# A change to a kernel

A Trainium2 kernel in raw Bass. Each change is traced through the code before it is run; then its result is given, and at the end why.

## The inputs

From the reference program:

~~~python
kernel_name = 'mk_xattn_ffn_d1_seqx_r8_ae4e09'
~~~

The reference program's inputs, by name, type and shape:

~~~text
x: float32 [8, 128, 128]
ctx_1024: float32 [8, 128, 128]
L0_xattn_wq: float32 [128, 128]
L0_xattn_bq: float32 [128]
L0_xattn_wk: float32 [128, 128]
L0_xattn_bk: float32 [128]
L0_xattn_wv: float32 [128, 128]
L0_xattn_bv: float32 [128]
L0_xattn_wo: float32 [128, 128]
L0_xattn_bo: float32 [128]
L0_ffn_norm_scale: float32 [128]
L0_ffn_gate_w: float32 [32, 128]
L0_ffn_gate_b: float32 [32]
L0_ffn_w1: float32 [32, 256, 128]
L0_ffn_b1: float32 [32, 256]
L0_ffn_w2: float32 [32, 128, 128]
L0_ffn_b2: float32 [32, 128]
~~~

## The kernel

This version passes the check below. Parts that the changes do not touch are left out, as marked.

~~~python
from contextlib import ExitStack
import numpy as np
import concourse.bass as bass
from concourse import mybir
F32 = mybir.dt.float32
BF16 = mybir.dt.bfloat16
I32 = mybir.dt.int32
U32 = mybir.dt.uint32
ALU = mybir.AluOpType
ACT = mybir.ActivationFunctionType
AX = mybir.AxisListType
P = 128
B = 8
D = 128
H = 16
DK = D // H
G = 4
HP = H // 2
E = 32
# ... lines 20 to 36 stand in the diff
    p = np.arange(P)
    c[:, C_ID:C_ID + P] = np.eye(P)
    c[:, C_TRI:C_TRI + P] = p[:, None] < p[None, :]
    c[:, C_IOTA:C_IOTA + E] = np.arange(E)
    c[:, C_BASE:C_BASE + E] = TOK * np.arange(E)
# ... lines 42 to 52 stand in the diff
    def sem(name):
        return ctx.enter_context(nc.semaphore(name))
# ... lines 55 to 61 stand in the diff
        yT_all = sb("yT_all", [P, B, P])
        yc = sb("yc", [P, 2, 2, P])
# ... lines 64 to 67 left out
        sc_sb = sb("sc_sb", [P, D])
        gate_sb = sb("gate_sb", [P, E])
# ... lines 70 to 81 stand in the diff
        small_rows = sb("small_rows", [P, NB], BF16)
        tri_bf = sb("tri_bf", [P, P], BF16)
        id_bf = sb("id_bf", [P, P], BF16)
        sel = sb("sel", [P, HP, P], BF16)
# ... lines 86 to 92 stand in the diff
        ve1 = sb("ve1", [P, B])
# ... lines 94 to 96 left out
        parts = sb("parts", [P, 2, H, 8, DK], BF16)
        res = sb("res", [P, 2, H, DK])
        qk_sb = sb("qk_sb", [P, 2, 2, HP, P], BF16)
        v_ext = sb("v_ext", [P, 2, H, 32])
# ... lines 101 to 105 left out
        pT = sb("pT", [P, 2, 2, HP // 2, P])
# ... lines 107 to 123 left out
        rows = sb("rows", [P, 2, K, ROW])
# ... lines 125 to 127 left out
        top_all = sb("top_all", [P, B, K])
        ew = sb("ew", [P, B, K])
        sw = sb("sw", [P, B])
        rsw = sb("rsw", [P, B])
        w_all = sb("w_all", [P, B, K])
        hot = sb("hot", [P, K, E])
        m_bf = sb("m_bf", [P, E], BF16)
        m_sum = sb("m_sum", [P, E], BF16)
# ... lines 136 to 160 stand in the diff
        glu = sb("glu", [P, 2, 2, FF])
        lin = sb("lin", [P, 2, 2, FF])
        sg = sb("sg", [P, 2, 2, FF])
        gs = sb("gs", [P, 2, 2, FF])
        hid = sb("hid", [P, 2, 2, FF])
        hidT = sb("hidT", [P, 2, 2, P])
        y_sb = sb("y_sb", [P, U, 2, D])
        dest = sb("dest", [P, U, 2], U32)
# ... lines 169 to 175 stand in the diff
        bank = [scores[0][:, 0:512], scores[0][:, 512:1024], scores[1][:, 0:512], scores[1][:, 512:1024]]
        bank += [ctx.enter_context(nc.psum_tensor(f"bank{i}", [P, 512], F32))[:, :] for i in range(4, 8)]
# ... lines 178 to 181 left out
        cst_ld = sem("cst_ld")
        sbias_ld = sem("sbias_ld")
        wqkv_ld = sem("wqkv_ld")
        ln_ld = sem("ln_ld")
# ... lines 186 to 192 stand in the diff
        rows_zero = sem("rows_zero")
# ... lines 194 to 200 left out
        xbo_done = sem("xbo_done")
# ... lines 202 to 213 stand in the diff
        kpart_done = sem("kpart_done")
# ... lines 215 to 243 left out
        ve2_done = sem("ve2_done")
# ... lines 245 to 251 stand in the diff
        g_done = sem("g_done")
# ... lines 253 to 275 left out
        cnt_mm = sem("cnt_mm")
        plan_step = sem("plan_step")
        diag_done = sem("diag_done")
        plan_mm = sem("plan_mm")
        tab_done = sem("tab_done")
        inv_done = sem("inv_done")
        aside_done = sem("aside_done")
        xt_ld = [sem(f"xt_ld{i}") for i in range(U)]
        xtT_mm = sem("xtT_mm")
# ... lines 285 to 293 left out
        y_mm = sem("y_mm")
        ysb_done = sem("ysb_done")
        dest_done = sem("dest_done")
        code_done = sem("code_done")
# ... lines 298 to 315 left out
        def pair_steps(fn, engine):
            for i in range(U):
                fn(0, i, True, True, i >= 2, i >= 3)
            for i in range(U):
                fn(1, i, True, True, True, True)
            with engine.Fori(2, PAIRS // U - 1) as n:
                for i in range(U):
                    fn(n, i, True, True, True, True)
            for i in range(U):
                fn(PAIRS // U - 1, i, i < U - 1, True, True, True)
            for i in range(3):
                fn(PAIRS // U, i, False, False, i < 2, True)
        def from_slot(n, i, q):
            return not isinstance(n, int) or U * n + i >= q
        def table(engine, kind, row, start, count, top):
            _, vals = nc.values_load_multi_w_load_instructions(
                tab[0:1, row, bass.ds(start, count)], engines=(kind,), min_val=0, max_val=top,
                skip_runtime_bounds_check_because="the plan clamps the expert to E-1 and the row to the expert's")
            return list(vals)
# ... lines 335 to 347 left out
        def _(sp):
            sp.dma_start(sb_row[:, :], small_b).then_inc(sbias_ld, 16)
            x_rows = x.rearrange("(b p) d -> p b d", p=P)
            ctx_rows = ctxT.rearrange("i (b t) -> i b t", b=B)
            sp.dma_start(x_sb[:, 0:4, :], x_rows[:, 0:4]).then_inc(x_ld[0], 16)
            sp.dma_start(x_sb[:, 4:8, :], x_rows[:, 4:8]).then_inc(x_ld[1], 16)
            sp.dma_start(cst[:, :], consts).then_inc(cst_ld, 16)
            sp.dma_start(wkv_sb[:, :], wkvT).then_inc(wqkv_ld, 16)
            sp.dma_start(wq_sb[:, :], wqT).then_inc(wqkv_ld, 16)
            sp.dma_start(cT_all[:, 0:2, :], ctx_rows[:, 0:2]).then_inc(c_ld[0], 16)
            sp.wait_ge(ssplit, 5)
            sp.wait_ge(rows_zero, 1)
            sp.dma_start(small_rows[0:3, :], sb_part[0:1, :, :]).then_inc(sbias_out, 16)
            sp.dma_start(cT_all[:, 2:8, :], ctx_rows[:, 2:8]).then_inc(c_ld[1], 16)
# ... lines 362 to 370 stand in the diff
                sp.dma_start(yc[:, r % 2, 0, :], yT_all[:, r, :]).then_inc(yc_ld[r % 2], 16)
                sp.dma_start(yc[:, r % 2, 1, :], cT_all[:, r, :]).then_inc(yc_ld[r % 2], 16)
            def count_sent(r):
                sp.wait_ge(sent[r % 2], 16 * K * (r // 2 + 1))
# ... lines 375 to 377 left out
            for b in range(B):
                if b in (5, 6):
                    sp.wait_ge(proj_mm, b - 1)
# ... lines 381 to 413 stand in the diff
            for b in order:
                src = returned[0:K * TOK, :].rearrange("(k b p) d -> b p k d", k=K, p=P)
                sp.dma_start(fin[:, b, :, :], src[b]).then_inc(fin_ld[b], 16)
            for b in (2, 3, 4, 0, 1, 5, 6, 7):
                sp.wait_ge(acc_done[b], K)
                sp.dma_start(out[b * P:(b + 1) * P, :], acc[:, b, :]).then_inc(out_st, 16)
# ... lines 420 to 426 stand in the diff
            pool.memset(mx_part[:, :, :], 0.0).then_inc(pool_set, 1)
            pool.memset(rows[:, :, :, :], 0.0).then_inc(pool_set, 1)
# ... lines 429 to 435 stand in the diff
                pool.wait_ge(ve1_done, h + 1)
# ... lines 437 to 439 left out
            pool.wait_ge(x_ld[1], 16)
# ... lines 441 to 446 stand in the diff
                        out=routed, out_offset=bass.IndirectOffsetOnAxis(ap=pos[:, par, k:k + 1], axis=0),
                        in_=rows[:, par, k, :], in_offset=None).then_inc(sent[par], 16)
            def step(n, par, a, b, c, p):
                t = 2 * n + par
                if c:
                    pool.wait_ge(sent_rows[par], n)
                    pool.sem_inc(pool_turn, 1)
                    code = cst[:, bass.ds(C_CODE + K * (t - 2), K)]
                    pool.tensor_copy(rows[:, par, :, D], code).then_inc(code_set, 1)
                    pool.wait_ge(rank_mm, t - 1)
                    pool.tensor_tensor(m_sum[:, :], m_sum[:, :], m_bf[:, :], ALU.add).then_inc(msum_done, 1)
# ... lines 458 to 468 left out
            def pstep(n, i, xin, work, mid, end):
                if end:
                    q, buf = U * n + i, (i + 1) % U
                    pool.wait_ge(ysb_done, q - 2)
                    pool.wait_ge(dest_done, q - 2)
                    pool.sem_inc(pool_turn, 1)
                    for h in range(2):
                        pool.indirect_dma_start(
                            out=returned,
                            out_offset=bass.IndirectOffsetOnAxis(ap=dest[:, buf, h:h + 1], axis=0),
                            in_=y_sb[:, buf, h, :], in_offset=None).then_inc(back[buf], 16)
# ... lines 480 to 495 left out
        def _(act):
            act.dma_start(bo_sb[:, :], bo.to_broadcast([P, D])).then_inc(ln_ld, 16)
            act.dma_start(sc_sb[:, :], scale.to_broadcast([P, D])).then_inc(ln_ld, 16)
            act.dma_start(gb_sb[:, :], gate_b.to_broadcast([P, E])).then_inc(ln_ld, 16)
            def copy(dst, src):
                return act.activation(dst, src, ACT.Copy)
            for h in range(2):
                act.wait_ge(yT_mm, h + 1)
                copy(yT_all[:, 4 * h:4 * h + 4, :], bank[h]).then_inc(yT_done, 1)
            def project_out(r, par):
# ... lines 506 to 512 stand in the diff
                act.wait_ge(st_mm[half], t)
                act.activation(pT[:, half, :, :, :], scores[half][:, :].rearrange("p (j i s) -> p j i s", j=2, i=HP // 2),
                               ACT.Exp, scale=float(DK) ** -0.5).then_inc(exp_done[half], 1)
            def step(n, par, a, b, c, p):
                t = 2 * n + par
                if b:
                    act.wait_ge(m_turn_mm, t)
                    copy(mT_sb[:, :], m_turned).then_inc(mT_done, 1)
                if a:
                    act.wait_ge(k_mm, t + 1)
                    copy(qk_sb[:, par, 1, :, :], turned[0].rearrange("p (i s) -> p i s", i=HP)).then_inc(k_done, 1)
# ... lines 524 to 542 left out
            def pstep(n, i, xin, work, mid, end):
                q, par = U * n + i, i % 2
                if xin:
                    act.wait_ge(xtT_mm, q + 2)
                    copy(xtT[:, 1 - par, :, :], bank[5 - par][:, 0:2 * P]).then_inc(xtT_done, 1)
                if mid:
                    act.wait_ge(hidT_mm, q - 1)
                    copy(hidT[:, par, :, :], bank[6 + par][:, 0:2 * P]).then_inc(hidT_done, 1)
                if end:
                    buf = (i + 1) % U
                    act.wait_ge(y_mm, q - 2)
                    if from_slot(n, i, U + 3):
                        act.wait_ge(back[buf], 32 * (n if i == U - 1 else n - 1))
                    copy(y_sb[:, buf, :, :], bank[3 - par][:, 0:2 * D]).then_inc(ysb_done, 1)
                if work:
                    act.wait_ge(glu_done, q + 1)
                    act.activation(sg[:, par, :, :], glu[:, par, :, :], ACT.Sigmoid, scale=ALPHA).then_inc(sg_done, 1)
# ... lines 560 to 563 left out
            for b in range(ACT_ROWS):
                act.wait_ge(fin_ld[b], 16)
                for k in range(K):
                    ins = act.activation(weighed_sb[:, b, k, :], fin[:, b, k, :], ACT.Copy, scale=w_all[:, b, k:k + 1])
                ins.then_inc(weighed, 1)
        @block.tensor
        def _(pe):
# ... lines 571 to 576 left out
            for b in range(B):
                if b % 4 == 0:
                    pe.wait_ge(y_done, b + 4)
                ins = pe.transpose(bank[b // 4][:, (b % 4) * P:(b % 4 + 1) * P], y_all[:, b, :], ident)
# ... lines 581 to 592 left out
            def turn_parts(par_bank, which):
                for i in range(HP):
                    src = parts[:, which, 2 * i:2 * i + 2, :, :].rearrange("p h s d -> p (h s d)")
                    ins = pe.transpose(turned[par_bank][:, i * P:(i + 1) * P], src, id_bf[:, :])
# ... lines 597 to 599 left out
            def scores_half(half, par):
                for l in range(HP // 2):
                    for jj in range(2):
                        i = HP // 2 * half + l
                        ins = pe.matmul(scores[half][:, 512 * jj + P * l:512 * jj + P * l + P],
                                        split_head(par, 0, i, jj), split_head(par, 1, i, jj), start=True, stop=True)
                ins.then_inc(s_mm[half], 1)
            def shifted_half(half, par):
                for l in range(HP // 2):
                    for jj in range(2):
                        i = HP // 2 * half + l
                        dst = scores[half][:, 512 * jj + P * l:512 * jj + P * l + P]
                        pe.matmul(dst, sel[64 * jj:64 * jj + 64, i, :], mT_sb[64 * jj:64 * jj + 64, :],
                                  start=True, stop=False)
                        ins = pe.matmul(dst, split_head(par, 1, i, jj), split_head(par, 0, i, jj),
                                        start=False, stop=True)
                ins.then_inc(st_mm[half], 1)
            def weigh_values(half, par):
                for g in range(2 * half, 2 * half + 2):
                    for j in range(G):
                        h = G * g + j
                        ins = pe.matmul(bank[7][32 * j:32 * j + 32, g * P:(g + 1) * P], v_ext[:, par, h, :],
                                        pT[:, half, h % 2, h // 2 - HP // 2 * half, :], start=True, stop=True)
                return ins
            def step(n, par, a, b, c, p):
# ... lines 625 to 686 left out
                if b:
# ... lines 688 to 690 left out
                    for g in range(G):
                        ins = pe.transpose(bank[4][:, g * P:(g + 1) * P], oT[:, g, :], ident)
# ... lines 693 to 710 left out
            pe.wait_ge(const_set, 6)
# ... lines 712 to 781 stand in the diff
                dve.tensor_copy(dst[:, 0, :], src).then_inc(done, 1)
                dve.wait_ge(done, 1)
                dve.tensor_tensor(mid[:, 0, :], src, dst[:, 0, :], ALU.subtract).then_inc(done, 1)
                dve.wait_ge(done, 2)
                dve.tensor_copy(dst[:, 1, :], mid[:, 0, :]).then_inc(done, 1)
                dve.wait_ge(done, 3)
                dve.tensor_tensor(mid[:, 1, :], mid[:, 0, :], dst[:, 1, :], ALU.subtract).then_inc(done, 1)
                dve.wait_ge(done, 4)
                dve.tensor_copy(dst[:, 2, :], mid[:, 1, :]).then_inc(done, 1)
            dve.memset(ones_bf[:, :], 1.0).then_inc(const_set, 1)
            dve.memset(three_bf[:, :], 0.0).then_inc(three_set, 1)
# ... lines 793 to 806 left out
            for b in range(B):
                dve.wait_ge(rs1_done, b // 4 + 1)
                dve.tensor_scalar(y_all[:, b, :], x_sb[:, b, :], mv1[:, b, 0:1], rs1[:, b:b + 1],
                                  ALU.subtract, ALU.mult).then_inc(y_done, 1)
            dve.wait_ge(cst_ld, 16)
            dve.tensor_copy(id_bf[:, :], ident).then_inc(const_set, 1)
            dve.tensor_copy(tri_bf[:, :], cst[:, C_TRI:C_TRI + P]).then_inc(const_set, 1)
            dve.tensor_scalar(sel[:, :, :], cst[:, C_IOTA:C_IOTA + HP, None].to_broadcast([P, HP, P]),
                              cst[:, C_PAIR:C_PAIR + 1], None, ALU.is_equal).then_inc(const_set, 1)
            dve.memset(ones_f[:, :], 1.0).then_inc(const_set, 1)
            dve.memset(ones_e[:, :], 1.0).then_inc(const_set, 1)
# ... lines 818 to 824 stand in the diff
            def third_part(which, second, slots, done):
                dve.tensor_tensor(parts[:, which, :, slots, :], res[:, which, :, None, :].to_broadcast([P, H, 2, DK]),
                                  parts[:, which, :, second, :], ALU.subtract).then_inc(done, 1)
            def row_max(half):
                return dve.tensor_reduce(mx[:, :, HP // 2 * half:HP // 2 * (half + 1)],
                                         scores[half][:, :].rearrange("p (j i t) -> p j i t", j=2, i=HP // 2),
                                         AX.X, ALU.max).then_inc(max_done, 1)
            def step(n, par, a, b, c, p):
# ... lines 833 to 865 left out
                if c:
                    dve.bn_stats(st2[:, :], x2[:, bass.ds(t - 2, 1), :]).then_inc(st2_done, 1)
                    dve.wait_ge(st2_done, t - 1)
                if a:
                    dve.wait_ge(p2_done, 2 * t + 2)
                    third_part(0, slice(3, 5), slice(6, 8), qpart_done)
                if c:
                    dve.bn_aggr(mv2[:, :], st2[:, :]).then_inc(mv2_done, 1)
                    dve.wait_ge(mv2_done, t - 1)
                    dve.tensor_scalar(ve2[:, :], mv2[:, 1:2], 1.0 + EPS, EPS * EPS, ALU.mult, ALU.add).then_inc(ve2_done, 1)
                    dve.scalar_tensor_tensor(out=tmp[:, :], in0=x2[:, bass.ds(t - 2, 1), :], scalar=mv2[:, 0:1],
                                             in1=sc_sb[:, :], op0=ALU.subtract, op1=ALU.mult).then_inc(tmp_done, 1)
# ... lines 878 to 891 stand in the diff
                    dve.wait_ge(g_done, t - 1)
# ... lines 893 to 895 left out
                    dve.tensor_copy(top_all[:, bass.ds(t - 2, 1), :], top[:, 0:K]).then_inc(keep_done, 1)
                    dve.max_index(topi[:, :], top[:, :], g_sb[:, :]).then_inc(topi_done, 1)
                    dve.wait_ge(topi_done, t - 1)
                    dve.tensor_tensor(hot[:, :, :], cst[:, None, C_IOTA:C_IOTA + E].to_broadcast([P, K, E]),
                                      topi[:, 0:K, None].to_broadcast([P, K, E]), ALU.is_equal).then_inc(hot_done, 1)
# ... lines 901 to 924 left out
                if c:
                    dve.wait_ge(plhot_done, t - 1)
                    with nc.allow_low_precision(reason="row numbers below 2**15 are exact"):
                        dve.tensor_reduce(pos[:, par, :], pl_hot[:, :, :], AX.X, ALU.add).then_inc(pos_done, 1)
                if b:
                    dve.wait_ge(rden_done, t)
                    dve.tensor_tensor(on[:, :].rearrange("p (h d) -> p h d", h=H), o16[:, :, 0:DK],
                                      rden[:, :, :].to_broadcast([P, H, DK]), ALU.mult).then_inc(on_done, 1)
            steps(step, dve)
            dve.wait_ge(keep_done, B)
# ... lines 935 to 987 stand in the diff
                if end:
                    buf = (i + 1) % U
                    if from_slot(n, i, U + 3):
                        dve.wait_ge(back[buf], 32 * (n if i == U - 1 else n - 1))
                    dve.wait_ge(code_done, q - 2)
                    dve.sem_inc(dve_turn, 1)
# ... lines 994 to 1000 stand in the diff
                    dve.tensor_scalar(glu[:, par, :, :], hb[:, :, 0:FF], LIMIT, None, ALU.min).then_inc(glu_done, 1)
                    dve.tensor_scalar(lin[:, par, :, :], hb[:, :, FF:2 * FF], LIMIT, -LIMIT, ALU.min,
                                      ALU.max).then_inc(lin_done, 1)
                    dve.wait_ge(sg_done, q + 1)
                    dve.tensor_tensor(gs[:, par, :, :], glu[:, par, :, :], sg[:, par, :, :], ALU.mult).then_inc(gs_done, 1)
                    dve.wait_ge(gs_done, q + 1)
                    if from_slot(n, i, 2):
                        dve.wait_ge(hidT_mm, q - 1)
                    dve.scalar_tensor_tensor(out=hid[:, par, :, :], in0=lin[:, par, :, :], scalar=1.0,
                                             in1=gs[:, par, :, :], op0=ALU.add, op1=ALU.mult).then_inc(hid_done, 1)
# ... lines 1011 to 1027 left out
            dve.tensor_tensor(c3[:, :], mv3[:, :, 0], rs3[:, :], ALU.mult).then_inc(a3_done, 1)
            dve.wait_ge(a3_done, 2)
            for b in range(B):
                dve.tensor_scalar(xr[:, b, :], x2[:, b, :], a3[:, b:b + 1], c3[:, b:b + 1],
                                  ALU.mult, ALU.subtract).then_inc(xr_done, 1)
            for bs in ([2, 3], [4, 5], [6, 7]):
                weighted_sum(dve, bs)
def kernel(x, ctx_1024, L0_xattn_wq, L0_xattn_bq, L0_xattn_wk, L0_xattn_bk, L0_xattn_wv, L0_xattn_bv,
           L0_xattn_wo, L0_xattn_bo, L0_ffn_norm_scale, L0_ffn_gate_w, L0_ffn_gate_b, L0_ffn_w1, L0_ffn_b1,
           L0_ffn_w2, L0_ffn_b2):
# ... lines 1038 to 1045 stand in the diff
        "wqT": np.asarray(L0_xattn_wq).T,
        "wkvT": np.concatenate([np.asarray(L0_xattn_wk).T, np.asarray(L0_xattn_wv).T], axis=1),
        "small_b": np.concatenate([np.asarray(v) for v in (L0_xattn_bq, L0_xattn_bk, L0_xattn_bv)]).reshape(1, NB),
# ... lines 1049 to 1057 stand in the diff
    nc = bacc.Bacc("TRN2", target_bir_lowering=False, num_devices=1)
    args = {k: nc.dram_tensor(f"in_{k}", v.shape, mybir.dt.from_np(v.dtype), kind="ExternalInput").ap()
            for k, v in arrays.items()}
    out = nc.dram_tensor("out_0", (TOK, D), F32, kind="ExternalOutput").ap()
    build(nc, out=out, **args)
    r = run_bass_kernel_spmd(nc, [{f"in_{k}": v for k, v in arrays.items()}], core_ids=[0])
    return r.results[0]["out_0"].reshape(B, P, D)
~~~

## The check

Each version is built for the chip and then run in the instruction-level simulator with its race detector on. The run must end, and the outputs must be finite and agree with the reference within bounds. A version can fail by a data race, a semaphore race, a deadlock, NaN or inf, wrong values, a read of memory that it has not written, or a refusal by the build. The simulator fills memory that was never written with NaN and refuses most reads of bytes that still belong to an earlier tile.

## Change 1, to the kernel above

~~~diff
--- before.py
+++ after.py
@@ -20,17 +20,22 @@
 K = 4
 FF = 128
 TOK = B * P
-TILES = 64
+C = 64
+FIRST = E // 2
+UNITS = 64
+TILES = FIRST + UNITS // 2
 PAIRS = TILES // 2
+WB = 8
 ACT_ROWS = 2
 U = 4
 ROW = D + 4
 LIMIT = 7.0
+ROUND = 3.0 * 2.0 ** 22
 ALPHA = 1.702
 EPS = 1e-5
-C_ID, C_TRI, C_IOTA, C_BASE, C_CODE, C_P, C_DUMMY, C_STEP = 0, 128, 256, 288, 320, 352, 353, 417
-C_PAIR = C_STEP + B
-C_END = C_PAIR + 1
+C_ID, C_TRI, C_IOTA, C_BASE, C_CODE, C_P, C_DUMMY = 0, 128, 256, 288, 320, 352, 353
+C_PAIR = C_DUMMY + UNITS // 2
+C_NEXT, C_HALF, C_PART, C_END = C_PAIR + 1, C_PAIR + 2, C_PAIR + 3, C_PAIR + 4
 NB = 3 * D
 def shape_constants():
     c = np.zeros((P, C_END), np.float32)
@@ -42,11 +47,17 @@
     b, k = np.meshgrid(np.arange(B), np.arange(K), indexing="ij")
     c[:, C_CODE:C_CODE + B * K] = (k * TOK + b * P).reshape(-1)[None, :] + p[:, None]
     c[:, C_P] = p
-    c[:, C_DUMMY:C_DUMMY + TILES] = K * TOK + P * np.arange(TILES)[None, :] + p[:, None]
-    c[:, C_STEP:C_STEP + B] = P * np.arange(B)
+    c[:, C_DUMMY:C_DUMMY + UNITS // 2] = K * TOK + P * np.arange(FIRST, TILES)[None, :] + p[:, None]
+    c[:, C_NEXT] = p + 1
+    c[:, C_HALF] = p % C
+    c[:, C_PART] = np.where(p < 3 * E, p % E, -1)
     c[:, C_PAIR] = np.where(p % 64 < 24, p % 8, -1)
     return c
-def build(nc, x, ctxT, wqT, wkvT, small_b, woT, bo, scale, gateT, gate_b, w1T, w2T, b12, consts, out):
+def blank_rows():
+    r = np.zeros((C, E, ROW), np.float32)
+    r[:, :, D] = K * TOK + C * np.arange(E)[None, :] + np.arange(C)[:, None]
+    return r
+def build(nc, x, ctxT, wqT, wkvT, small_b, woT, bo, scale, gateT, gate_b, w12T, b12, blank, consts, out):
     ctx = ExitStack()
     def sb(name, shape, dt=F32):
         return ctx.enter_context(nc.sbuf_tensor(name, shape, dt))
@@ -55,7 +66,6 @@
     with ctx:
         routed = nc.dram_tensor("routed", (E * TOK, ROW), F32, kind="Internal").ap()
         returned = nc.dram_tensor("returned", (K * TOK + TILES * P, D), F32, kind="Internal").ap()
-        bias_d = nc.dram_tensor("bias_parts", (3, P * 96), BF16, kind="Internal").ap()
         x_sb = sb("x_sb", [P, B, D])
         xbo = sb("xbo", [P, B, D])
         cT_all = sb("cT_all", [P, B, P])
@@ -70,12 +80,14 @@
         gb_sb = sb("gb_sb", [P, E])
         g_sb = sb("g_sb", [P, E])
         cst = sb("cst", [P, C_END])
-        w1_sb = sb("w1_sb", [P, E, 2 * FF])
-        w2_sb = sb("w2_sb", [P, E, D])
-        b_sb = sb("b_sb", [P, 96])
-        b_res = sb("b_res", [P, 2, 96])
-        b_part = sb("b_part", [P, 3, 96], BF16)
-        bias_rows = sb("bias_rows", [P, P * 96], BF16)
+        w12_sb = sb("w12_sb", [P, E, 2 * FF + D])
+        wb = sb("wb", [P, WB, 2, 2 * FF + D])
+        b_sb = sb("b_sb", [3 * E, 2 * FF + D])
+        b_res = sb("b_res", [3 * E, 2, 2 * FF + D])
+        b_part = sb("b_part", [3 * E, 3, 2 * FF + D], BF16)
+        bias_tab = sb("bias_tab", [P, 2 * FF + D], BF16)
+        oh_first = sb("oh_first", [P, E], BF16)
+        oh_unit = sb("oh_unit", [P, UNITS], BF16)
         sb_row = sb("sb_row", [1, NB])
         sb_res = sb("sb_res", [1, 2, NB])
         sb_part = sb("sb_part", [1, 3, NB], BF16)
@@ -86,7 +98,6 @@
         ones_bf = sb("ones_bf", [P, P], BF16)
         three_bf = sb("three_bf", [P, P], BF16)
         ones_f = sb("ones_f", [P, P])
-        zeros = sb("zeros", [P, ROW])
         ident = cst[:, C_ID:C_ID + P]
         st1 = sb("st1", [P, B, 6])
         mv1 = sb("mv1", [P, B, 2])
@@ -136,25 +147,26 @@
         place = sb("place", [P, E])
         pl_hot = sb("pl_hot", [P, K, E])
         pos = sb("pos", [P, 2, K], U32)
-        cnt = sb("cnt", [TILES, E])
-        over = sb("over", [TILES, E, B])
-        nt = sb("nt", [TILES, E])
-        ones_e = sb("ones_e", [TILES, E])
-        incl = sb("incl", [TILES, E])
-        excl = sb("excl", [TILES, E])
-        past = sb("past", [TILES, E])
-        plan = sb("plan", [TILES, 4])
-        ecol = sb("ecol", [TILES, 1])
-        e_hot = sb("e_hot", [TILES, E])
-        junk = sb("junk", [TILES, 2, E])
-        base_i = sb("base_i", [TILES, 1])
-        cnt_i = sb("cnt_i", [TILES, 1])
-        a_i = sb("a_i", [TILES, 1])
-        m_i = sb("m_i", [TILES, 1])
-        r0_i = sb("r0_i", [TILES, 1])
-        diag = sb("diag", [TILES, 4, TILES])
-        tab = sb("tab", [1, 2, TILES], I32)
-        inv = sb("inv", [P, 3, TILES])
+        cnt = sb("cnt", [UNITS, E])
+        share = sb("share", [UNITS, E])
+        whole = sb("whole", [UNITS, E])
+        nt = sb("nt", [UNITS, E])
+        ones_e = sb("ones_e", [UNITS, E])
+        incl = sb("incl", [UNITS, E])
+        excl = sb("excl", [UNITS, E])
+        past = sb("past", [UNITS, E])
+        plan = sb("plan", [UNITS, 4])
+        ecol = sb("ecol", [UNITS, 1])
+        e_hot = sb("e_hot", [UNITS, E])
+        junk = sb("junk", [UNITS, 2, E])
+        base_i = sb("base_i", [UNITS, 1])
+        cnt_i = sb("cnt_i", [UNITS, 1])
+        a_i = sb("a_i", [UNITS, 1])
+        m_i = sb("m_i", [UNITS, 1])
+        r0_i = sb("r0_i", [UNITS, 1])
+        diag = sb("diag", [UNITS, 4, UNITS])
+        tab = sb("tab", [1, 2, UNITS], I32)
+        inv = sb("inv", [P, 3, UNITS // 2])
         aside = sb("aside", [P, TILES])
         xt = sb("xt", [P, U, 2, ROW])
         xtT = sb("xtT", [P, 2, 2, P])
@@ -169,7 +181,7 @@
         dest_all = sb("dest_all", [P, TILES], U32)
         fin = sb("fin", [P, B, K, D])
         acc = y_all
-        weighed_sb = sb("weighed_sb", [P, ACT_ROWS, K, D])
+        weighed_sb = pT[:, 0:ACT_ROWS, 0, :, :]
         half_sum = yT_all[:, 0:2 * ACT_ROWS, :].rearrange("p (b k) d -> p b k d", b=ACT_ROWS)
         part_sum = cT_all[:, 0:ACT_ROWS, :]
         scores = [ctx.enter_context(nc.psum_tensor(f"scores{i}", [P, 1024], F32)) for i in range(2)]
@@ -186,7 +198,6 @@
         wo_ld = sem("wo_ld")
         ffw_ld = sem("ffw_ld")
         bias_ld = sem("bias_ld")
-        zero_set = sem("zero_set")
         filled = sem("filled")
         const_set = sem("const_set")
         three_set = sem("three_set")
@@ -202,12 +213,12 @@
         ssplit = sem("ssplit")
         sbias_out = sem("sbias_out")
         bsplit = sem("bsplit")
-        bias_out = sem("bias_out")
+        btab_set = sem("btab_set")
+        wb_ld = [sem(f"wb_ld{i}") for i in range(WB)]
         y_done = sem("y_done")
         yT_mm = sem("yT_mm")
         yT_done = sem("yT_done")
         proj_mm = sem("proj_mm")
-        p1_done = sem("p1_done")
         v_done = sem("v_done")
         r1_done = sem("r1_done")
         p2_done = sem("p2_done")
@@ -245,7 +256,6 @@
         rs2_done = sem("rs2_done")
         tmp_done = sem("tmp_done")
         code_set = sem("code_set")
-        t_done = sem("t_done")
         tT_mm = sem("tT_mm")
         tT_done = sem("tT_done")
         gate_mm = sem("gate_mm")
@@ -362,9 +372,7 @@
             sp.dma_start(wo_sb[:, :], woT).then_inc(wo_ld, 16)
             sp.dma_start(gate_sb[:, :], gateT).then_inc(wo_ld, 16)
             sp.dma_start(b_sb[:, :], b12).then_inc(bias_ld, 16)
-            sp.wait_ge(zero_set, 1)
-            sp.dma_start(routed.rearrange("(e r) c -> r e c", e=E)[0:P],
-                         zeros[:, None, :].to_broadcast([P, E, ROW])).then_inc(filled, 16)
+            sp.dma_start(routed.rearrange("(e r) c -> r e c", e=E)[0:C], blank).then_inc(filled, 16)
             sp.wait_ge(c_ld[1], 16)
             sp.wait_ge(yT_done, 2)
             def load_row(r):
@@ -381,33 +389,38 @@
                     load_row(b)
                     count_sent(b - 5)
                 e0, e1 = b * E // B, (b + 1) * E // B
-                sp.dma_start(w1_sb[:, e0:e1, :], w1T[:, e0:e1, :]).then_inc(ffw_ld, 16)
-                sp.dma_start(w2_sb[:, e0:e1, :], w2T[:, e0:e1, :]).then_inc(ffw_ld, 16)
-                if b == 3:
-                    sp.wait_ge(bsplit, 5)
-                    sp.dma_start(bias_d[:, 0:P * 64].rearrange("r (p c) -> p r c", p=P), b_part[:, :, 0:64]).then_inc(bias_out, 16)
-                    sp.dma_start(bias_d[:, P * 64:].rearrange("r (p c) -> p r c", p=P), b_part[:, :, 64:96]).then_inc(bias_out, 16)
-                if b == B - 1:
-                    sp.wait_ge(bias_out, 32)
-                    sp.wait_ge(rows_zero, 2)
-                    sp.dma_start(bias_rows[0:3, :], bias_d).then_inc(bias_out, 16)
+                sp.dma_start(w12_sb[:, e0:e1, :], w12T[:, e0:e1, :]).then_inc(ffw_ld, 16)
             for r in range(2, B - 2):
                 count_sent(r)
-            sp.wait_ge(tab_done, 1)
             for par in range(2):
                 sp.wait_ge(sent[par], 16 * K * (B // 2))
-            def load_pairs(n, again):
-                for i in range(U):
-                    if i % 2 == 0:
-                        r = table(sp, mybir.EngineType.SP, 1, 2 * U * n + 2 * i, 4, E * TOK - P)
-                    if again:
-                        sp.wait_ge(xtT_mm, U * n + i - U + 1)
-                        sp.wait_ge(code_done, U * n + i - U + 1)
-                    for h in range(2):
-                        sp.dma_start(xt[:, i, h, :], routed[bass.ds(r[2 * (i % 2) + h], P), :]).then_inc(xt_ld[i], 16)
-            load_pairs(0, False)
-            with sp.Fori(1, PAIRS // U) as n:
-                load_pairs(n, True)
+            def room(q):
+                if q >= U:
+                    sp.wait_ge(xtT_mm, q - U + 1)
+                    sp.wait_ge(code_done, q - U + 1)
+            def load_unit(q, h, half, row):
+                sp.dma_start(xt[C * half:C * half + C, q % U, h, :], routed[row, :]).then_inc(xt_ld[q % U], 16)
+            for q in range(FIRST // 2):
+                room(q)
+                for h in range(2):
+                    for half in range(2):
+                        e = 2 * (2 * q + h) + half
+                        load_unit(q, h, half, slice(e * TOK, e * TOK + C))
+            sp.wait_ge(tab_done, 1)
+            for q in range(FIRST // 2, PAIRS):
+                t = 2 * q - FIRST
+                if t % 4 == 0:
+                    rows_a = table(sp, mybir.EngineType.SP, 1, t, 4, E * TOK - C)
+                    rows_b = table(sp, mybir.EngineType.SP, 1, UNITS // 2 + t, 4, E * TOK - C)
+                    second = table(sp, mybir.EngineType.SP, 0, UNITS // 2 + t, 4, E - 1)
+                room(q)
+                for h in range(2):
+                    load_unit(q, h, 0, bass.ds(rows_a[t % 4 + h], C))
+                    load_unit(q, h, 1, bass.ds(rows_b[t % 4 + h], C))
+                if q >= FIRST // 2 + WB:
+                    sp.wait_ge(y_mm, q - WB + 1)
+                for h in range(2):
+                    sp.dma_start(wb[:, q % WB, h, :], w12T[:, bass.ds(second[t % 4 + h], 1), :]).then_inc(wb_ld[q % WB], 16)
             for i in range(U):
                 sp.wait_ge(back[i], 32 * (PAIRS // U))
             order = (2, 0, 3, 1, 4, 5, 6, 7)
@@ -420,7 +433,6 @@
             sp.wait_ge(out_st, 16 * B)
         @block.gpsimd
         def _(pool):
-            pool.memset(zeros[:, :], 0.0).then_inc(zero_set, 1)
             pool.memset(small_rows[:, :], 0.0).then_inc(rows_zero, 1)
             pool.memset(half_neg[:, :], -0.5).then_inc(pool_set, 1)
             pool.memset(v_ext[:, :, :, :], 0.0).then_inc(pool_set, 1)
@@ -429,7 +441,6 @@
             pool.memset(m_sum[:, :], 0.0).then_inc(msum_done, 1)
             for par in range(2):
                 pool.sem_inc(sent_rows[par], 1)
-            pool.memset(bias_rows[:, :], 0.0).then_inc(rows_zero, 1)
             pool.wait_ge(pool_set, 4)
             pool.memset(v_ext[:, :, :, DK:DK + 1], 1.0).then_inc(pool_set, 1)
             for h in range(2):
@@ -441,6 +452,26 @@
             pool.wait_ge(ln_ld, 48)
             pool.tensor_tensor(xbo[:, :, :], x_sb[:, :, :], bo_sb[:, None, :].to_broadcast([P, B, D]),
                                ALU.add).then_inc(xbo_done, 1)
+            pool.memset(bias_tab[:, :], 0.0).then_inc(btab_set, 1)
+            pool.memset(aside[:, 0:FIRST], 0.0).then_inc(btab_set, 1)
+            pool.wait_ge(cst_ld, 16)
+            pool.tensor_scalar(oh_first[:, :], cst[:, C_IOTA:C_IOTA + E], cst[:, C_PART:C_PART + 1], None,
+                               ALU.is_equal).then_inc(btab_set, 1)
+            pool.wait_ge(bias_ld, 16)
+            pool.tensor_copy(b_part[:, 0, :], b_sb[:, :]).then_inc(bsplit, 1)
+            pool.wait_ge(bsplit, 1)
+            pool.tensor_tensor(b_res[:, 0, :], b_sb[:, :], b_part[:, 0, :], ALU.subtract).then_inc(bsplit, 1)
+            pool.wait_ge(bsplit, 2)
+            pool.tensor_copy(b_part[:, 1, :], b_res[:, 0, :]).then_inc(bsplit, 1)
+            pool.wait_ge(bsplit, 3)
+            pool.tensor_tensor(b_res[:, 1, :], b_res[:, 0, :], b_part[:, 1, :], ALU.subtract).then_inc(bsplit, 1)
+            pool.wait_ge(bsplit, 4)
+            pool.tensor_copy(b_part[:, 2, :], b_res[:, 1, :]).then_inc(bsplit, 1)
+            pool.wait_ge(bsplit, 5)
+            pool.wait_ge(btab_set, 3)
+            for j in range(3):
+                pool.tensor_copy(bias_tab[E * j:E * (j + 1), :], b_part[E * j:E * (j + 1), j, :]).then_inc(btab_set, 1)
+                pool.wait_ge(btab_set, 4 + j)
             def scatter(par, ks):
                 for k in ks:
                     pool.indirect_dma_start(
@@ -506,7 +537,7 @@
                 act.wait_ge(proj_mm, r + 1)
                 kq = bank[6][:, 0:2 * D].rearrange("p (i h d) -> p i h d", i=2, h=H)
                 copy(parts[:, 1, :, 0:7:3, :], kq[:, 1, :, None, :].to_broadcast([P, H, 3, DK]))
-                copy(parts[:, 0, :, 0:3, :], kq[:, 0, :, None, :].to_broadcast([P, H, 3, DK])).then_inc(p1_done, 1)
+                copy(parts[:, 0, :, 0:3, :], kq[:, 0, :, None, :].to_broadcast([P, H, 3, DK]))
                 copy(v_ext[:, par, :, 0:DK],
                      bank[6][:, 2 * D:3 * D].rearrange("p (h d) -> p h d", h=H)).then_inc(v_done, 1)
             def exp_half(half, t):
@@ -712,70 +743,76 @@
             steps(step, pe)
             pe.wait_ge(msum_done, B + 1)
             pe.wait_ge(place_done, B)
-            pe.matmul(bank[7][0:TILES, 0:E], ones_bf[:, 0:TILES], m_sum[:, :], start=True, stop=True).then_inc(cnt_mm, 1)
+            pe.matmul(bank[7][0:UNITS, 0:E], ones_bf[:, 0:UNITS], m_sum[:, :], start=True, stop=True).then_inc(cnt_mm, 1)
             pe.wait_ge(plan_step, 1)
             busy(9)
             pe.wait_ge(diag_done, 1)
-            pe.matmul(bank[6][:, 0:4 * TILES], ones_f[0:TILES, :], diag[:, :, :], start=True, stop=True).then_inc(plan_mm, 1)
-            def turn_rows(n, i):
-                pe.wait_ge(xt_ld[i], 32 * n + 32)
+            pe.matmul(bank[6][:, 0:4 * UNITS], ones_f[0:UNITS, :], diag[:, :, :], start=True, stop=True).then_inc(plan_mm, 1)
+            def turn_rows(q):
+                pe.wait_ge(xt_ld[q % U], 64 * (q // U + 1))
                 for h in range(2):
-                    ins = pe.transpose(bank[4 + i % 2][:, h * P:(h + 1) * P], xt[:, i, h, 0:D], ident)
+                    ins = pe.transpose(bank[4 + q % 2][:, h * P:(h + 1) * P], xt[:, q % U, h, 0:D], ident)
                 ins.then_inc(xtT_mm, 1)
+            def layer(dst, q, h, src, cols, first):
+                t = 2 * q + h
+                for half in range(2):
+                    rows = slice(C * half, C * half + C)
+                    if q < FIRST // 2:
+                        e = 2 * t + half
+                        hot_col, w = oh_first[:, e:e + 1], w12_sb[:, e, cols]
+                    else:
+                        u = t - FIRST + half * UNITS // 2
+                        hot_col = oh_unit[:, u:u + 1]
+                        w = wb[:, q % WB, h, cols] if half else w12_sb[:, bass.ds(first, 1), cols]
+                    pe.matmul(dst[rows, :], hot_col.to_broadcast([P, C]), bias_tab[:, cols], start=True, stop=False)
+                    ins = pe.matmul(dst[rows, :], src[:, rows], w, start=False, stop=True)
+                return ins
             ex = {}
-            def pstep(n, i, xin, work, mid, end):
-                q, par = U * n + i, i % 2
-                def turn_next():
-                    if from_slot(n, i, 1):
+            def pstep(q):
+                par = q % 2
+                if q < PAIRS - 1:
+                    if q >= 1:
                         pe.wait_ge(xtT_done, q)
-                    turn_rows(n if i < U - 1 else n + 1, (i + 1) % U)
-                if xin and from_slot(n, i, 1):
-                    turn_next()
-                if i % 2 == 0:
-                    if work:
-                        ex["h"] = table(pe, mybir.EngineType.PE, 0, 2 * U * n + 2 * i, 4, E - 1)
-                    if end:
-                        ex["y"] = table(pe, mybir.EngineType.PE, 0, 2 * U * n + 2 * i - 6,
-                                        2 if isinstance(n, int) and q == PAIRS + 2 else 4, E - 1)
-                elif end and not from_slot(n, i, 4):
-                    ex["y"] = [None, None] + table(pe, mybir.EngineType.PE, 0, 0, 2, E - 1)
-                if work:
+                    turn_rows(q + 1)
+                if q < PAIRS:
+                    t = 2 * q - FIRST
+                    if t >= 0 and t % 4 == 0:
+                        ex["h"] = table(pe, mybir.EngineType.PE, 0, t, 4, E - 1)
+                    if q >= FIRST // 2:
+                        pe.wait_ge(wb_ld[q % WB], 32 * ((q - FIRST // 2) // WB + 1))
                     pe.wait_ge(xtT_done, q + 1)
-                    if from_slot(n, i, 2):
+                    if q >= 2:
                         pe.wait_ge(lin_done, q - 1)
                     for h in range(2):
-                        e = ex["h"][2 * par + h]
                         dst = bank[par][:, h * 2 * FF:(h + 1) * 2 * FF]
-                        pe.matmul(dst, three_bf[:, :], bias_rows[:, bass.ds(e * (2 * FF), 2 * FF)],
-                                  start=True, stop=False)
-                        ins = pe.matmul(dst, xtT[:, par, h, :], w1_sb[:, bass.ds(e, 1), :],
-                                        start=False, stop=True)
+                        ins = layer(dst, q, h, xtT[:, par, h, :], slice(0, 2 * FF), ex["h"][t % 4 + h] if t >= 0 else None)
                     ins.then_inc(h_mm, 1)
-                if mid:
+                if 2 <= q < PAIRS + 2:
+                    if q == 2:
+                        pe.wait_ge(tab_done, 1)
+                        pe.wait_ge(inv_done, 5)
                     pe.wait_ge(hid_done, q - 1)
-                    if from_slot(n, i, 4):
+                    if q >= 4:
                         pe.wait_ge(hidT_done, q - 3)
                     for h in range(2):
                         ins = pe.transpose(bank[6 + par][:, h * P:(h + 1) * P], hid[:, par, h, :], ident)
                     ins.then_inc(hidT_mm, 1)
-                if end:
+                if q >= 3:
+                    t = 2 * (q - 3) - FIRST
+                    if t >= 0 and t % 4 == 0:
+                        ex["y"] = table(pe, mybir.EngineType.PE, 0, t, 4, E - 1)
                     pe.wait_ge(hidT_done, q - 2)
                     for h in range(2):
-                        e = ex["y"][2 * par + h]
                         dst = bank[3 - par][:, h * D:(h + 1) * D]
-                        pe.matmul(dst, three_bf[:, :], bias_rows[:, bass.ds(e * D + E * 2 * FF, D)],
-                                  start=True, stop=False)
-                        ins = pe.matmul(dst, hidT[:, 1 - par, h, :], w2_sb[:, bass.ds(e, 1), :],
-                                        start=False, stop=True)
+                        ins = layer(dst, q - 3, h, hidT[:, 1 - par, h, :], slice(2 * FF, 2 * FF + D),
+                                    ex["y"][t % 4 + h] if t >= 0 else None)
                     ins.then_inc(y_mm, 1)
-                if not from_slot(n, i, 1):
-                    turn_next()
-            pe.wait_ge(ffw_ld, 16 * 2 * B)
-            pe.wait_ge(bias_out, 48)
+            pe.wait_ge(ffw_ld, 16 * B)
+            pe.wait_ge(btab_set, 6)
             busy(14)
-            pe.wait_ge(inv_done, 1)
-            turn_rows(0, 0)
-            pair_steps(pstep, pe)
+            turn_rows(0)
+            for q in range(PAIRS + 3):
+                pstep(q)
         @block.vector
         def _(dve):
             def split3(src, mid, dst, done):
@@ -818,7 +855,6 @@
             dve.wait_ge(pool_set, 5)
             dve.wait_ge(xbo_done, 1)
             dve.wait_ge(ln_ld, 48)
-            dve.wait_ge(bias_ld, 16)
             def second_part(which, slots):
                 dve.tensor_copy(parts[:, which, :, slots, :],
                                 res[:, which, :, None, :].to_broadcast([P, H, 3, DK])).then_inc(p2_done, 1)
@@ -878,14 +914,12 @@
                 if a:
                     dve.wait_ge(q_mm, t + 1)
                     dve.tensor_copy(qk_sb[:, par, 0, :, :], turned[1].rearrange("p (i s) -> p i s", i=HP)).then_inc(q_done, 1)
-                if not b and not c:
-                    split3(b_sb[:, :], b_res, b_part, bsplit)
                 if c:
                     dve.wait_ge(tmp_done, t - 1)
                     dve.wait_ge(rs2_done, t - 1)
                     dve.wait_ge(sent_rows[par], n)
                     dve.tensor_scalar(rows[:, par, :, 0:D], tmp[:, None, :].to_broadcast([P, K, D]), rs2[:, 0:1], None,
-                                      ALU.mult).then_inc(t_done, 1)
+                                      ALU.mult)
                     dve.wait_ge(gate_mm, t - 1)
                     dve.scalar_tensor_tensor(out=g_sb[:, :], in0=g_ps, scalar=rs2[:, 0:1], in1=gb_sb[:, :],
                                              op0=ALU.mult, op1=ALU.add).then_inc(g_done, 1)
@@ -935,53 +969,61 @@
             dve.tensor_tensor(ew[:, :, :], top_all[:, :, :], top_all[:, :, 0:1].to_broadcast([P, B, K]),
                               ALU.subtract).then_inc(wsub_done, 1)
             dve.wait_ge(cnt_mm, 1)
-            dve.tensor_copy(cnt[:, :], bank[7][0:TILES, 0:E]).then_inc(plan_step, 1)
-            dve.wait_ge(plan_step, 1)
-            dve.tensor_tensor(over[:, :, :], cnt[:, :, None].to_broadcast([TILES, E, B]),
-                              cst[0:TILES, None, C_STEP:C_STEP + B].to_broadcast([TILES, E, B]),
-                              ALU.is_gt).then_inc(plan_step, 1)
+            dve.tensor_scalar(share[:, :], bank[7][0:UNITS, 0:E], 1.0 / C, 0.5 / C - 0.5 - 1.0 / C, ALU.mult,
+                              ALU.add).then_inc(plan_step, 1)
+            dve.tensor_copy(cnt[:, :], bank[7][0:UNITS, 0:E]).then_inc(plan_step, 1)
             dve.wait_ge(plan_step, 2)
-            dve.tensor_reduce(nt[:, :], over[:, :, :], AX.X, ALU.add).then_inc(plan_step, 1)
+            dve.tensor_scalar(whole[:, :], share[:, :], ROUND, None, ALU.add).then_inc(plan_step, 1)
             dve.wait_ge(plan_step, 3)
+            dve.tensor_scalar(nt[:, :], whole[:, :], -ROUND, 0.0, ALU.add, ALU.max).then_inc(plan_step, 1)
+            dve.wait_ge(plan_step, 4)
             dve.tensor_tensor_scan(incl[:, :], ones_e[:, :], nt[:, :], 0.0, ALU.mult, ALU.add).then_inc(plan_step, 1)
-            dve.wait_ge(plan_step, 4)
+            dve.wait_ge(plan_step, 5)
             dve.tensor_tensor(excl[:, :], incl[:, :], nt[:, :], ALU.subtract).then_inc(plan_step, 1)
-            dve.tensor_scalar(past[:, :], incl[:, :], cst[0:TILES, C_P:C_P + 1], None, ALU.is_le).then_inc(plan_step, 1)
-            dve.wait_ge(plan_step, 6)
+            dve.tensor_scalar(past[:, :], incl[:, :], cst[0:UNITS, C_P:C_P + 1], None, ALU.is_le).then_inc(plan_step, 1)
+            dve.wait_ge(plan_step, 7)
             dve.tensor_reduce(ecol[:, :], past[:, :], AX.X, ALU.add).then_inc(plan_step, 1)
-            dve.wait_ge(plan_step, 7)
+            dve.wait_ge(plan_step, 8)
             dve.tensor_scalar(plan[:, 0:1], ecol[:, :], float(E - 1), None, ALU.min).then_inc(plan_step, 1)
-            dve.wait_ge(plan_step, 8)
-            dve.tensor_scalar(e_hot[:, :], cst[0:TILES, C_IOTA:C_IOTA + E], plan[:, 0:1], None,
+            dve.wait_ge(plan_step, 9)
+            dve.tensor_scalar(e_hot[:, :], cst[0:UNITS, C_IOTA:C_IOTA + E], plan[:, 0:1], None,
                               ALU.is_equal).then_inc(plan_step, 1)
-            dve.wait_ge(plan_step, 9)
+            dve.wait_ge(plan_step, 10)
             dve.tensor_tensor_reduce(out=junk[:, 0, :], in0=e_hot[:, :], in1=excl[:, :], scale=1.0, scalar=0.0,
                                      op0=ALU.mult, op1=ALU.add, accum_out=base_i[:, :]).then_inc(plan_step, 1)
             dve.tensor_tensor_reduce(out=junk[:, 1, :], in0=e_hot[:, :], in1=cnt[:, :], scale=1.0, scalar=0.0,
                                      op0=ALU.mult, op1=ALU.add, accum_out=cnt_i[:, :]).then_inc(plan_step, 1)
-            dve.wait_ge(plan_step, 11)
-            dve.tensor_scalar(a_i[:, :], base_i[:, :], cst[0:TILES, C_P:C_P + 1], -float(P), ALU.subtract,
+            dve.wait_ge(plan_step, 12)
+            dve.tensor_scalar(a_i[:, :], base_i[:, :], cst[0:UNITS, C_NEXT:C_NEXT + 1], -float(C), ALU.subtract,
                               ALU.mult).then_inc(plan_step, 1)
-            dve.tensor_scalar(m_i[:, :], cnt_i[:, :], -float(P), 0.0, ALU.add, ALU.max).then_inc(plan_step, 1)
-            dve.wait_ge(plan_step, 13)
+            dve.tensor_scalar(m_i[:, :], cnt_i[:, :], -float(C), 0.0, ALU.add, ALU.max).then_inc(plan_step, 1)
+            dve.wait_ge(plan_step, 14)
             dve.tensor_tensor(r0_i[:, :], a_i[:, :], m_i[:, :], ALU.min).then_inc(plan_step, 1)
-            dve.wait_ge(plan_step, 14)
+            dve.wait_ge(plan_step, 15)
             dve.scalar_tensor_tensor(out=plan[:, 1:2], in0=plan[:, 0:1], scalar=float(TOK), in1=r0_i[:, :],
                                      op0=ALU.mult, op1=ALU.add).then_inc(plan_step, 1)
             dve.tensor_tensor(plan[:, 2:3], a_i[:, :], r0_i[:, :], ALU.subtract).then_inc(plan_step, 1)
             dve.tensor_tensor(plan[:, 3:4], cnt_i[:, :], r0_i[:, :], ALU.subtract).then_inc(plan_step, 1)
-            dve.wait_ge(plan_step, 17)
-            dve.tensor_tensor(diag[:, :, :], cst[0:TILES, None, C_ID:C_ID + TILES].to_broadcast([TILES, 4, TILES]),
-                              plan[:, :, None].to_broadcast([TILES, 4, TILES]), ALU.mult).then_inc(diag_done, 1)
+            dve.wait_ge(plan_step, 18)
+            dve.tensor_tensor(diag[:, :, :], cst[0:UNITS, None, C_ID:C_ID + UNITS].to_broadcast([UNITS, 4, UNITS]),
+                              plan[:, :, None].to_broadcast([UNITS, 4, UNITS]), ALU.mult).then_inc(diag_done, 1)
             dve.wait_ge(plan_mm, 1)
-            dve.tensor_copy(tab[:, :, :], bank[6][0:1, 0:2 * TILES].rearrange("p (a i) -> p a i", a=2)).then_inc(tab_done, 1)
-            dve.tensor_scalar(inv[:, 0, :], bank[6][:, 2 * TILES:3 * TILES], cst[:, C_P:C_P + 1], None, ALU.is_gt)
-            dve.tensor_scalar(inv[:, 1, :], bank[6][:, 3 * TILES:4 * TILES], cst[:, C_P:C_P + 1], None,
-                              ALU.is_le).then_inc(inv_done, 1)
-            dve.wait_ge(inv_done, 1)
+            dve.tensor_copy(tab[:, :, :], bank[6][0:1, 0:2 * UNITS].rearrange("p (a i) -> p a i", a=2)).then_inc(tab_done, 1)
+            dve.tensor_scalar(oh_unit[:, :], bank[6][:, 0:UNITS], cst[:, C_PART:C_PART + 1], None,
+                              ALU.is_equal).then_inc(inv_done, 1)
+            for half in range(2):
+                part, units = slice(C * half, C * half + C), half * UNITS // 2
+                low = bank[6][part, 2 * UNITS + units:2 * UNITS + units + UNITS // 2]
+                high = bank[6][part, 3 * UNITS + units:3 * UNITS + units + UNITS // 2]
+                dve.tensor_scalar(inv[part, 0, :], low, cst[part, C_HALF:C_HALF + 1], None, ALU.is_gt).then_inc(inv_done, 1)
+                dve.tensor_scalar(inv[part, 1, :], high, cst[part, C_HALF:C_HALF + 1], None,
+                                  ALU.is_le).then_inc(inv_done, 1)
+            dve.wait_ge(inv_done, 5)
             dve.tensor_tensor(inv[:, 2, :], inv[:, 0, :], inv[:, 1, :], ALU.max).then_inc(inv_done, 1)
-            dve.wait_ge(inv_done, 2)
-            dve.tensor_tensor(aside[:, :], inv[:, 2, :], cst[:, C_DUMMY:C_DUMMY + TILES], ALU.mult).then_inc(aside_done, 1)
+            dve.wait_ge(inv_done, 6)
+            dve.wait_ge(btab_set, 6)
+            dve.tensor_tensor(aside[:, FIRST:TILES], inv[:, 2, :], cst[:, C_DUMMY:C_DUMMY + UNITS // 2],
+                              ALU.mult).then_inc(aside_done, 1)
             dve.wait_ge(aside_done, 1)
             def pstep(n, i, xin, work, mid, end):
                 q, par = U * n + i, i % 2
@@ -994,7 +1036,7 @@
                     dve.tensor_copy(dest[:, buf, :], dest_all[:, bass.ds(2 * U * n + 2 * i - 6, 2)]).then_inc(dest_done, 1)
                 if work:
                     hb = bank[par][:, :].rearrange("p (i f) -> p i f", i=2)
-                    dve.wait_ge(xt_ld[i], 32 * n + 32)
+                    dve.wait_ge(xt_ld[i], 64 * n + 64)
                     dve.tensor_tensor(dest_all[:, bass.ds(2 * U * n + 2 * i, 2)], xt[:, i, :, D],
                                       aside[:, bass.ds(2 * U * n + 2 * i, 2)], ALU.max).then_inc(code_done, 1)
                     dve.wait_ge(h_mm, q + 1)
@@ -1038,8 +1080,8 @@
     import concourse.bacc as bacc
     from concourse.bass_utils import run_bass_kernel_spmd
     w1 = np.asarray(L0_ffn_w1).reshape(E, FF, 2, D)
-    b1 = np.asarray(L0_ffn_b1).reshape(E, FF, 2).transpose(0, 2, 1).reshape(P, -1)
-    b2 = np.asarray(L0_ffn_b2).reshape(P, -1)
+    b1 = np.asarray(L0_ffn_b1).reshape(E, FF, 2).transpose(0, 2, 1).reshape(E, 2 * FF)
+    b2 = np.asarray(L0_ffn_b2)
     arrays = {
         "x": np.asarray(x).reshape(TOK, D),
         "ctxT": np.asarray(ctx_1024).reshape(TOK, D).T,
@@ -1049,9 +1091,10 @@
         "woT": np.asarray(L0_xattn_wo).T, "bo": np.asarray(L0_xattn_bo).reshape(1, D),
         "scale": np.asarray(L0_ffn_norm_scale).reshape(1, D),
         "gateT": np.asarray(L0_ffn_gate_w).T, "gate_b": np.asarray(L0_ffn_gate_b).reshape(1, E),
-        "w1T": w1.transpose(3, 0, 2, 1).reshape(D, E, 2 * FF),
-        "w2T": np.asarray(L0_ffn_w2).transpose(2, 0, 1),
-        "b12": np.concatenate([b1, b2], axis=1),
+        "w12T": np.concatenate([w1.transpose(3, 0, 2, 1).reshape(D, E, 2 * FF),
+                                np.asarray(L0_ffn_w2).transpose(2, 0, 1)], axis=2),
+        "b12": np.tile(np.concatenate([b1, b2], axis=1), (3, 1)),
+        "blank": blank_rows(),
         "consts": shape_constants(),
     }
     arrays = {k: np.ascontiguousarray(v) for k, v in arrays.items()}
~~~

### Trace

**Step 1. The hunks in order.**
- Constants: C=64, FIRST=16, UNITS=64, TILES=48, PAIRS=24, WB=8, ROUND. The `C_*` columns are renumbered and `blank_rows` is new.
- SBUF: `w12_sb`, `wb`, 96-partition `b_*`, `bias_tab`, `oh_first`, `oh_unit`. `zeros`, `bias_rows` and the DRAM tensor `bias_d` go. Plan buffers take UNITS partitions, and `weighed_sb` aliases `pT`.
- Semaphores: `zero_set`, `bias_out`, `p1_done`, `t_done` go; `btab_set` and `wb_ld[8]` come.
- SP: fill from `blank`; merged weight loads; an unrolled loop of `xt` and `wb` loads.
- Pool: bias split, one-hot, `aside[:, 0:FIRST]`.
- ACT: one increment is dropped.
- PE: `layer`, unrolled `pstep`, banks 0-7.
- DVE: new plan arithmetic, `oh_unit`, `inv` by halves, `xt_ld` at 64 per round.
- Host: merged, tiled arrays.

**Step 2. Space and shapes.** `wb` takes 8·2·384·4 = 24576 bytes, and `bias_rows` gave back 12288·2 = 24576. The larger bias buffers add about 5.2 KB. `zeros`, `weighed_sb` and `over` return 5648 bytes, so the total falls. `pT[:, 0:2, 0, :, :]` is [128,2,4,128], the shape of the old `weighed_sb`. ACT writes it only after `fin_ld[b]`. That follows all `back` counts, hence PE's last attention matmul.

**Step 3. Is the unit count right?** `share` is (cnt-0.5)/64 - 0.5. For cnt=64 it is 0.492, which rounds to 0. For 65 it is 0.508, giving 1. For 128 it is 1.492, giving 1. For 0 it is -0.508, giving -1, and `ALU.max` lifts that to 0. ROUND is 1.5·2^23, where fp32 spacing is 1, and the sum is stored as fp32 before it is subtracted. The total over experts is at most 4096/64 = 64, so the units suffice.

**Step 4. Which rows does a unit read?** For an active unit, `a_i` = (p+1-base)·64 ≥ 64 and r0 = min(a, cnt-64). Rows r0 to r0+63 therefore lie below cnt and were scattered. A unit past the end uses expert 31. If cnt<64, r0=0 reads the blank-filled rows; otherwise it reads r0=cnt-64. In both cases a-r0 ≥ 64, so `inv[...,0]` marks all 64 rows. No row unwritten in `routed` is read.

**Step 5. Destinations.** Blank codes run 4096+64e+slot, so 4096 to 6143. `C_DUMMY` columns start at 4096+128·16 = 6144 and end at 10239; `returned` has 4096+6144 = 10240 rows. The two sets are disjoint and in bounds. `ALU.max` selects the dummy for an invalid row and the code for a valid one, since `aside` is then 0. For the first 16 tiles `aside` is zeroed by Pool, and DVE's `wait_ge(btab_set, 6)` precedes `pstep`.

**Step 6. plan_step by hand.** share 1, cnt 2, whole 3, nt 4, incl 5, excl 6, past 7, ecol 8, plan0 9, e_hot 10, base 11, cnt_i 12, a 13, m 14, r0 15, then 16, 17, 18. Every wait names the last producer it needs. PE, however, holds `wait_ge(plan_step, 1)` and then `busy(9)`. Value 1 formerly followed the only read of bank 7; now the `cnt` copy of bank 7 comes after it. Does `busy` write bank 7? Its body is left out. PE's next printed bank write is bank 6, after `diag_done`. This stays a risk without a printed line that makes it a fault.

**Step 7. xt loads.** Pair q gets four DMAs, +64 on `xt_ld[q % U]`. PE waits 64(q//4+1), and DVE waits 64n+64. Pair 4 first waits `xtT_mm` 1 and `code_done` 1; pair 23 waits 20 of each. Both readers of the old slot have then finished, so increments of two rounds never mix. Pairs 4-7 need DVE's `pstep`, which starts after the plan. The plan needs nothing from SP's later queue, so no cycle forms before `wait_ge(tab_done, 1)`.

**Step 8. wb ring.** Pair 8 fills slot 0, and PE waits 32. Pair 16 reuses slot 0 after `y_mm` ≥ 9, which is pair 8's last use; PE then waits 64. Pair 23 waits `y_mm` ≥ 16. `y_mm` 9 comes at PE step 11, which turns pair 12 at most, already loaded when SP stands at 16. The table reads start at t=0,4,...,28; row 0's second half ends at 32+28+4 = 64. The [128,1,384] source into [128,384] has equal counts, like `sb_part[0:1, :, :]` into `small_rows[0:3, :]`.

**Step 9. The PE layer.** `hot_col.to_broadcast([P, C])` is K=128, M=64. Output starts at partition 0 or 64, which are legal column positions. The bias matmul has `start=True`, and the weight matmul follows at once in the same quadrants. The Trainium skill's PSUM page says a first matmul clears bits over the bank and the written quadrants, not data. The h=1 group's clear therefore leaves finished h=0 sums intact. `oh_first` matches partitions e, 32+e and 64+e, and `bias_tab` holds parts 0, 1, 2 there. Partitions 96-127 are -1 in `C_PART`, and `bias_tab` was memset there.

**Step 10. Bank order in the unrolled loop.** Bank 6 is read by DVE for `tab`, `oh_unit` and four `inv` ops. PE first overwrites it at q=2, behind `wait_ge(inv_done, 5)`; increments 1 to 5 come after exactly those reads. The first `oh_unit` and table use at q=8 is later still. `turn_rows(0)` no longer waits for `inv_done`, but writes bank 4 only after `xt_ld[0]`, which follows every scatter. At q, transpose q+1 goes to bank 4+(q+1)%2 after `xtT_done` ≥ q, so pair q-1's copy is complete. Banks 0/1 use `lin_done` q-1. Banks 2/3 rely on `hidT_done` q-2, which ACT gives after the previous y copy of that bank. `ex["y"]` starts at q=11, t=0, and covers q=11,12; the last, q=26, uses the load of q=25.

**Step 11. Pool and removed semaphores.** `bsplit` runs 1 to 5, each consumer waiting. The copies go 32j to 32j on the same partitions, after `btab_set` 3. Is `bias_ld` reachable? SP issues `b12` after `ssplit` and `rows_zero`, which come before Pool's wait, so yes. PE waits `btab_set` 6 and `ffw_ld` 128 = 16·8. `rows_zero` 2, `bias_out` and `zero_set` lose their waits with them. No printed wait names `p1_done` or `t_done`; `v_done` follows the first on ACT's FIFO, and DVE's later `pos_done` follows the second.

**Step 12. Weighing.** Arithmetic, addresses, rings and counts close. The riskiest new printed access is the hid transpose into bank 6, closed by `pe.wait_ge(inv_done, 5)`. The main doubt is `plan_step` 1 against the second read of bank 7, which would be a data race if `busy` writes there. The printed lines do not establish it, so the forecast is a pass with a real remainder on B.

Verdict before the run: it passes the check (chance of passing: 64 in 100).

### Result

The version failed with a data race.

~~~text
PsumBankConflict: PSUM bank conflict (core 0): PE WRITE(bank7) and the earlier DVE READ(bank7) both use PSUM bank 7, partitions 0-31, and nothing orders them: the earlier instruction is DVE instruction #274 and engine PE is only synchronized with DVE instructions through #273.
Prior Instruction I-4206 : DVE TensorCopy out=[dt.float32@cnt_set:[[32, 64], [1, 32]]] in=[dt.float32@bank7_set:[[512, 64], [1, 32]]]  update:S[plan_step]++1
Current Instruction I-2436 :  PE Matmult wait:S[plan_step]>=1 out=[dt.float32@bank7_set:[[512, 128], [1, 512]]] in=[dt.bfloat16@ones_bf_set:[[128, 128], [0, 4], [1, 128]], dt.bfloat16@ones_bf_set:[[128, 128], [1, 128]]] start_tensor_calc=True stop_tensor_calc=True tile_size=(128, 128) tile_position=(0, 0) 
~~~

## Trying a fix

Step 6 found this fault. The Matmult that writes all of bank 7 after `wait:S[plan_step]>=1` is what `busy(9)` issues, and DVE instruction #274 is the `cnt` copy, whose increment makes `plan_step` 2. A count of 1 covers only #273, the `share` read, so the wait has to be 2.

~~~diff
--- before.py
+++ after.py
@@ -745,5 +745,5 @@
             pe.wait_ge(place_done, B)
             pe.matmul(bank[7][0:UNITS, 0:E], ones_bf[:, 0:UNITS], m_sum[:, :], start=True, stop=True).then_inc(cnt_mm, 1)
-            pe.wait_ge(plan_step, 1)
+            pe.wait_ge(plan_step, 2)
             busy(9)
             pe.wait_ge(diag_done, 1)
~~~

Both DVE reads of bank 7 raise `plan_step`, and the copy's increment is the second, so a wait for 2 orders `busy(9)` behind both. DVE reaches 2 after `cnt_mm` alone, so no cycle forms, and no space or later count changes. The remaining risk is a second fault that this early stop hid, in the unrolled loops, the register-held tables or the half-partition matmuls, none of which ran. Chance of passing: 71 in 100.

The patched version passed the check.

The pass confirms that a wait for 2 closes the reported conflict, and no second fault showed; the patched version was not run on a chip. The patch cures the fault and holds `busy(9)` behind one more DVE read, giving up only that overlap. No printed line shows another place to mend. The body of `busy` is left out: that `busy(9)` issued the Matmult is read from the message, whose wait is the printed one directly before the call. The forecast's "none of which ran" is unproven: the message shows how far PE had come, not whether SP's unrolled loads had begun.

## Why change 1 failed

The rule is on the Trainium skill's PSUM page: two engines may not access one bank and 32-partition quadrant at once. Before the change the `cnt` copy was the plan's only printed read of the bank and made the first increment. A chip would be exposed too: an overlap raises `PSUM_COLLISION` and mostly gives the reader wrong data. Even without overlap, an early matmul could replace the counts before they are copied.

The trace in hindsight. Step 6 found the place and the pair of accesses, then let the matter go as "a risk without a printed line that makes it a fault", and step 12 forecast a pass.

What was assumed is that the wait might guard nothing. The printed code speaks against that. `pe.wait_ge(plan_step, 1)` stands directly before `busy(9)`, and the planning matmul after it has its own `pe.wait_ge(diag_done, 1)`. So the evident use of the `plan_step` wait is to hold `busy(9)` off a bank that the plan is still reading, and bank 7 is the one read at that step. A wait value kept while a read was put before the old one should have decided the forecast for a failure.

Step 6's phrase "Every wait names the last producer it needs" holds for DVE's waits only. Step 2's "so the total falls" is false too, though harmless, since the version was built and run. It leaves out `bias_tab`, `oh_first`, `oh_unit`, `share` and `whole`, which add 1216 bytes per partition, while `cst`, `inv`, `aside` and `dest_all` shrink by only 660. By the printed shapes the total rises by about 92 bytes. Step 10's "increments 1 to 5 come after exactly those reads" leaves out the `tab` copy, which raises `tab_done` instead; PE's `pe.wait_ge(tab_done, 1)` at q=2 covers that read. Step 12 called the hid transpose into bank 6 the riskiest new printed access; the fault was the new order of the reads of bank 7. The patched version's pass fits steps 7, 8 and 10 on the rings and the bank order.

To carry over. When a change adds a read of a PSUM bank next to an existing one, or puts a new increment before an existing one on a step-counting semaphore, recheck every wait on that semaphore in the other engines. A wait whose only follower is filler work may still guard the bank which that work overwrites.
